# A change to a kernel

A Trainium2 kernel in Tile. Each change is traced through the code before it is run; then its result is given, and at the end why.

## The inputs

From the reference program:

~~~python
kernel_name = 'mk_decoder_postln_d1_seqx_r2_1d0daa'
~~~

The reference program's inputs, by name, type and shape:

~~~text
x: float32 [8, 224, 512]
ctx_768: float32 [8, 750, 384]
L0_attn_norm_w: float32 [512]
L0_attn_Wq: float32 [512, 1024]
L0_attn_Wkv: float32 [512, 2048]
L0_attn_Wo: float32 [1024, 512]
L0_attn_q_gamma: float32 [16, 64]
L0_attn_k_gamma: float32 [16, 64]
L0_xattn_Wq: float32 [512, 1024]
L0_xattn_Wk: float32 [384, 1024]
L0_xattn_Wv: float32 [384, 1024]
L0_xattn_Wo: float32 [1024, 512]
L0_xattn_bo: float32 [512]
L0_ffn_w_gate: float32 [2048, 512]
L0_ffn_w_up: float32 [2048, 512]
L0_ffn_w_down: float32 [512, 2048]
~~~

## The kernel

This version passes the check below. Parts that the changes do not touch are left out, as marked.

~~~python
from contextlib import ExitStack
from functools import partial
import concourse.bass as bass
import concourse.tile as tile
from concourse import mybir
from concourse._compat import with_exitstack
from concourse.masks import make_identity
F32 = mybir.dt.float32
BF16 = mybir.dt.bfloat16
AF = mybir.ActivationFunctionType
ALU = mybir.AluOpType
AX = mybir.AxisListType
# ... lines 13 to 19 left out
B, S, DIM = 8, 224, 512
SC, CD = 750, 384
HEADS, DH = 16, 64
INNER = HEADS * DH
HID = 2048
P = 128
Q32 = 32
KEYS = ((0, P), (P, S - P))
NT = len(KEYS)
NX = B * S // P
KD = DIM // P
KC = CD // P
NPAIR = HEADS // 2
CT = 125
NCT = SC // CT
HALF = SC // 2
NSUM = 5
QH = 4
NCHUNK = 4
CHUNK = DIM * HID // P // NCHUNK
PIECE = 1024
# ... lines 41 to 47 left out
def decoder_block(ctx: ExitStack, tc: tile.TileContext, a: dict, out: bass.AP):
# ... lines 49 to 64 left out
    ws = [wpool.tile([P, KD, INNER], F32, tag="w", name=n) for n in ("wq", "wk", "wv")]
# ... lines 66 to 69 left out
    norm_w = const.tile([P, KD, 1], F32, name="norm_w")
# ... lines 71 to 83 left out
    for i in range(4, NX // 2):
# ... lines 85 to 87 left out
    for i in range(NX // 2, NX):
        load_x(i)
    dram = ctx.enter_context(tc.tile_pool(name="dram", bufs=1, space=bass.MemoryType.DRAM))
    room = wpool.tile([P, KD * INNER], F32, tag="w", name="w_room")
# ... lines 92 to 119 left out
    room_steps = room_sums(0), room_sums(1)
# ... lines 121 to 129 left out
    def rsqrt(y, v):
        nc.gpsimd.tensor_tensor(
            y, v, mhalf.to_broadcast([P, v.shape[-1]]), ALU.pow
        )
    def statistics(y, mv, ve):
# ... lines 135 to 137 left out
        nc.vector.tensor_scalar(ve, mv[:, 1:2], LN_EPS, None, ALU.add)
    def layernorm(tiles):
        n = len(tiles)
        mv = stat.tile([P, n, 2], F32, tag=f"ln_mv{n}", name="ln_mv")
        ve = stat.tile([P, n, 1], F32, tag=f"ln_ve{n}", name="ln_ve")
        rs = stat.tile([P, n, 1], F32, tag=f"ln_rs{n}", name="ln_rs")
        for j, i in enumerate(tiles):
            statistics(x[i], mv[:, j, :], ve[:, j, :])
        rsqrt(rs[:, :, 0], ve[:, :, 0])
        def scale():
            for j, i in enumerate(tiles):
                nc.vector.tensor_scalar(
                    x[i], x[i], mv[:, j, 0:1], rs[:, j, :], ALU.subtract, ALU.mult
                )
        return scale
# ... lines 153 to 159 left out
    needs = [
        range(-(-S * b // P), -(-S * (b + 1) // P)) for b in range(B)
    ]
    completes = [range(S * b // P, S * (b + 1) // P) for b in range(B)]
# ... lines 164 to 171 left out
    def project_out(ps, oT, w, i, name, pairs=(0, NPAIR), mm=None):
        if pairs[0] == 0:
            mm = ps.tile([P, DIM], F32, tag="mm", name=name)
        c = i * P % (2 * S)
        n = min(P, 2 * S - c)
        for k in range(*pairs):
            for at, row, m in ((c, 0, n), (0, n, P - n)):
                if m:
                    nc.tensor.matmul(
                        mm[row : row + m, :],
                        lhsT=oT[:, k, at : at + m],
# ... lines 183 to 187 left out
    def half_products(product, a, b, sums_a, sums_b, dest, parts, acc, third=None, fill=None):
        def filling(n):
            for _ in range(n if fill else 0):
                fill.pop(0)()
        between = bool(fill)
        (a11, a12), (_, a22) = a
        (b11, _), (b21, b22) = b
# ... lines 195 to 220 left out
        if between:
            nc.gpsimd.tensor_tensor(c22, c22, u4, ALU.add)
            nc.scalar.copy(c11, z_)
            nc.gpsimd.tensor_tensor(c11, c11, m1, ALU.add)
        else:
            nc.gpsimd.tensor_tensor(c11, c11, m1, ALU.add)
            nc.gpsimd.tensor_tensor(c22, c22, u4, ALU.add)
# ... lines 228 to 231 left out
        nc.vector.tensor_tensor(c21, w_, u2, ALU.add)
# ... lines 233 to 237 left out
    G = 2 * S
    NG = B // 2
    NS = NG * NPAIR
    NB = S // Q32
    TAIL = G % P
    first = [-(-G * g // P) for g in range(NG + 1)]
    closed = [range(G * g // P, G * (g + 1) // P) for g in range(NG)]
    opened = [range(first[g], first[g + 1]) for g in range(NG)]
    with tc.tile_pool(name="a_sb", bufs=2) as sb, tc.tile_pool(
        name="a_mm", bufs=3, space=PSUM
    ) as ps_mm, tc.tile_pool(name="a_sc", bufs=2, space=PSUM) as ps_sc, tc.tile_pool(
        name="a_ov", bufs=1, space=PSUM
    ) as ps_ov, tc.manual_schedule(engines=ENGINES):
        xnT = sb.tile([P, KD, 2 * G], F32, name="xnT", bufs=1)
        rms = stat.tile([P, NX], F32, name="rms", bufs=1)
        rms_rs = stat.tile([P, NX], F32, name="rms_rs", bufs=1)
        sums_x = sb.tile([P, 4, KD // 2, S], F32, name="x_sums", bufs=1)
        work = room.rearrange("p (s i k n) -> p s i k n", s=4, i=4, n=P)
        sums_qk = dram.tile([P, NPAIR, 4, KD // 2, P], F32, name="qk_sums")
        trs, mms = {}, {}
        xn, qk, sq_qk, inv, v, oT, rcs = {}, {}, {}, {}, {}, {}, {}
# ... lines 259 to 261 left out
        def square(i):
            sq = sb.tile([P, DIM], BF16, name="sq_x", bufs=1)
            nc.scalar.activation(sq, x[i], AF.Square, accum_out=rms[:, i : i + 1])
        def rms_norms(i0, i1):
            r = rms[:, i0:i1]
            nc.vector.tensor_scalar(r, r, 1.0 / DIM, RMS_EPS, ALU.mult, ALU.add)
            rsqrt(rms_rs[:, i0:i1], r)
        def scale_x(i, eng=None):
            xn[i] = sb.tile([P, DIM], F32, name="xn")
            rs = rms_rs[:, i : i + 1]
            if eng is None:
                nc.scalar.activation(xn[i], x[i], AF.Identity, scale=rs)
            else:
                eng.tensor_scalar(xn[i], x[i], rs, None, ALU.mult)
        def transpose_xn(i):
            y = xn.pop(i)
            trs[i] = tr = ps_mm.tile([P, KD, P], F32, tag="mm", name="tr_x")
            for k in range(KD):
                nc.tensor.transpose(tr[:, k, :], y[:, k * P : (k + 1) * P], ident)
        def copy_xn(i):
            c = i * P % (2 * G)
            nc.vector.tensor_tensor(
                xnT[:, :, c : c + P], trs.pop(i), norm_w.to_broadcast([P, KD, P]),
                ALU.mult,
# ... lines 286 to 289 left out
        def block_qk(m, w, cols):
# ... lines 291 to 298 left out
            for k in range(KD):
                nc.tensor.matmul(
# ... lines 301 to 304 left out
                    stop=(k == KD - 1),
# ... lines 306 to 309 left out
        def sum_weights(hp, i):
            q, k = ([w[:, 2 * kh : 2 * kh + 2, hp * P : (hp + 1) * P] for kh in range(2)]
                for w in (wq, wk))
            t = [work[:, hp % 4, j] for j in range(4)]
            y, p, r = (
                (t[0], k[0], q[0]), (t[1], k[1], t[0]), (t[2], k[1], k[0]), (t[3], q[1], t[1]),
            )[i]
            nc.gpsimd.tensor_tensor(y, p, r, ALU.subtract)
            if i == 3:
                nc.sync.dma_start(out=sums_qk[:, hp], in_=work[:, hp % 4])
# ... lines 320 to 325 left out
        def sum_input(g, i):
            (a11, a12), (a21, a22) = input_blocks(g)
            t = [sums_x[:, j] for j in range(4)]
            y, p, q, op = (
                (t[0], a21, a22, ALU.add),
# ... lines 331 to 375 left out
        def head_norms(m):
            quarter = sb.tile([P, 4 * NB], F32, name="nm_q", bufs=1)
            nc.vector.tensor_reduce(
                quarter, sq_qk[m].rearrange("p w (b c) -> p (w b) c", c=Q32), AX.X, ALU.add,
                apply_transpose=True,
            )
            other = sb.tile([P, 4 * NB], F32, name="nm_o", bufs=1)
            for q in range(P // Q32):
                o = q ^ 1
                nc.vector.tensor_copy(
                    other[q * Q32 : (q + 1) * Q32], quarter[o * Q32 : (o + 1) * Q32]
                )
            nc.vector.tensor_tensor(quarter, quarter, other, ALU.add)
            nc.vector.tensor_scalar(quarter, quarter, 1e-24, None, ALU.max)
            inv[m] = sb.tile([P, 2, 2 * NB, 1], F32, name="nm_i")
            rsqrt(inv[m].rearrange("p w b o -> p (w b o)"), quarter)
        def scale_qk(m):
            rb, r = sq_qk.pop(m), inv.pop(m)
            for w in range(2):
                nc.vector.transpose(rb[:, w], r[:, w].to_broadcast([P, 2 * NB, Q32]))
            for w in range(2):
                nc.vector.scalar_tensor_tensor(
                    qk[m][:, w], qk[m][:, w], gscale[:, w, m % NPAIR, :], rb[:, w],
                    ALU.mult, ALU.mult,
                )
        def project_v(i, c):
            mm = ps_mm.tile([P, 512], F32, tag="mm", name="mm_v")
            at = i * P % (2 * G)
            for k in range(KD):
                nc.tensor.matmul(
# ... lines 406 to 409 left out
                    stop=(k == KD - 1),
# ... lines 411 to 415 left out
        def self_scores(m):
            qT, kT = qk[m][:, 0], qk[m][:, 1]
            scs = []
            for u in range(2):
                sc = ps_sc.tile([P, 2, 512], F32, tag="sc", name="sc_a")
                sc = sc[:, :, 0 : NT * S].rearrange("p j (t q) -> p j t q", t=NT)
                scs.append(sc)
                for kt, (k0, n) in enumerate(KEYS):
                    for j in range(2):
                        h0, c = j * DH, u * S
                        nc.tensor.matmul(
                            sc[:n, j, kt, :],
                            lhsT=kT[h0 : h0 + DH, c + k0 : c + k0 + n],
                            rhs=qT[h0 : h0 + DH, c : c + S],
# ... lines 430 to 433 left out
            for u in range(2):
                pr, sc = prs[u], scs[u]
                for y, f, by in ((sc, AF.Tanh, 1.0 / SOFTCLAMP), (pr, AF.Exp, SOFTCLAMP * SCALE)):
                    for kt, (_, n) in enumerate(KEYS):
                        calls.append(partial(
# ... lines 439 to 441 left out
        def inverse_sums(m):
            quarter = sb.tile([P, 2, 2, NB, NT, P // Q32], F32, name="sm_q", bufs=1)
            for u in range(2):
                nc.vector.tensor_reduce(
                    quarter[:, u, :, :, :, 0].rearrange("p j b t -> p j t b"),
                    prs[u].rearrange("p j t (b c) -> p j t b c", c=Q32),
                    AX.X, ALU.add, apply_transpose=True,
                )
                yield
            flat = quarter.rearrange("p u j b t g -> p (u j b t) g")
            for g in range(1, P // Q32):
                nc.vector.tensor_copy(
                    flat[:Q32, :, g], flat[g * Q32 : (g + 1) * Q32, :, 0]
                )
            tot = sb.tile([Q32, 2, 2, NB], F32, name="sm_t", bufs=1)
            nc.vector.tensor_reduce(
                tot.rearrange("p u j b -> p (u j b)"),
                quarter[:Q32].rearrange("p u j b t g -> p (u j b) (t g)"), AX.X, ALU.add,
            )
            isum = sb.tile([P, 2, 2 * NB, 1], F32, name="sm_i", bufs=1)
            for j in range(2):
                nc.vector.reciprocal(
                    isum[:Q32, j, :, 0].rearrange("p (u b) -> p u b", u=2), tot[:, :, j]
                )
            for g in range(1, P // Q32):
                nc.vector.tensor_copy(
                    isum[g * Q32 : (g + 1) * Q32, g // 2, :, 0],
                    isum[:Q32, g // 2, :, 0],
                )
            rcs[m] = sb.tile([P, 2, S], F32, name="rc_a", bufs=1)
            for j in range(2):
                half = slice(j * DH, (j + 1) * DH)
                nc.vector.transpose(
                    rcs[m][half].rearrange("p u q -> p (u q)"),
                    isum[half, j].to_broadcast([DH, 2 * NB, Q32]),
                )
            yield
        def self_values(m):
            g, hp = divmod(m, NPAIR)
            ov = ps_ov.tile([P, 2, 256], F32, name="ov_a")
            for u in range(2):
                vt, pr = v[2 * g + u, hp // 4], prs[u]
                for kt, (_, n) in enumerate(KEYS):
                    for j in range(2):
                        h0, c = j * DH, (2 * hp + j) % 8 * DH
                        nc.tensor.matmul(
                            ov[h0 : h0 + DH, u, :S],
                            lhsT=vt[:n, kt, c : c + DH],
# ... lines 490 to 493 left out
            ovs[m] = ov
        def weigh(m):
            g, hp = divmod(m, NPAIR)
            ov = ovs.pop(m)
            oT[m] = sb.tile([P, 2, S], F32, name="oT", bufs=14)
            nc.vector.tensor_tensor(oT[m], ov[:, :, :S], rcs.pop(m), ALU.mult)
            if g % 2 == 0:
                if hp == 0:
                    tails[g] = sb.tile([P, NPAIR, TAIL], F32, name="oT_tail", bufs=1)
                nc.gpsimd.tensor_copy(tails[g][:, hp, :], oT[m][:, 1, S - TAIL :])
        def self_output(g, i, hp0=0, hp1=NPAIR):
            if hp0 == 0:
                outs[i] = ps_mm.tile([P, DIM], F32, tag="mm", name="mm_o")
            mm = outs[i]
            at = i * P - g * G
            for hp in range(hp0, hp1):
                o = oT[g * NPAIR + hp].rearrange("p u q -> p (u q)")
# ... lines 511 to 524 left out
            nc.vector.tensor_tensor(x[i], mm, x[i], ALU.add)
            due.append(i)
        ctx_even = xw = None
        CTX = KC * SC + 4 * HALF
        contexts = {}
        def open_context(b, t):
            contexts[b] = (
                t[:, : KC * SC].rearrange("p (k r s) -> p k r s", k=KC, r=2),
                t[:, KC * SC :].rearrange("p (i s) -> p i s", i=4),
            )
        def load_context(b):
            nc.sync.dma_start(
                out=contexts[b][0].rearrange("p k r s -> p k (r s)"),
                in_=a["ctxT"][b].rearrange("(k p) s -> p k s", p=P),
            )
        def sum_context(b, i):
            c, s = contexts[b]
            y, p, q, op = (
                (s[:, 0], c[:, 0, 1], c[:, 1, 1], ALU.add),
                (s[:, 1], s[:, 0], c[:, 0, 0], ALU.subtract),
                (s[:, 2], c[:, 0, 0], c[:, 0, 1], ALU.subtract),
                (s[:, 3], c[:, 1, 0], s[:, 1], ALU.subtract),
            )[i]
            nc.gpsimd.tensor_tensor(y, p, q, op)
        def load_blocks(j, g):
            src = a[("xattn_Wk", "xattn_Wv")[j]].rearrange("(k p) n -> p k n", p=P)
            c = 2 * g * P
            nc.sync.dma_start(out=xw[:, j, 0:KC], in_=src[:, :, c : c + P])
            nc.sync.dma_start(
                out=xw[:, j, KC : KC + 2], in_=src[:, 1:KC, c + P : c + 2 * P]
            )
            nc.sync.dma_start(out=xw[:, j, KC + 2 :], in_=sums_w[:, j, g])
        tails, outs, due, scales, ovs = {}, {}, [], [], {}
# ... lines 558 to 560 left out
        for _ in range(20):
# ... lines 562 to 582 left out
        nc.vector.tensor_scalar(gscale, gam, 1.0, DH**0.5, ALU.add, ALU.mult)
        head_norms(0)
        for i in range(4):
# ... lines 586 to 588 left out
            sum_weights(2, i)
# ... lines 590 to 597 left out
        for m in range(NS):
            g, hp = divmod(m, NPAIR)
            ahead = opened[g + 1] if g + 1 < NG else ()
            if m > 0:
                self_values(m - 1)
            calls = self_scores(m)
            if m > 0:
                weigh(m - 1)
# ... lines 606 to 616 stand in the diff
                f()
            sums = inverse_sums(m)
            next(sums)
            if m + 1 < NS:
# ... lines 621 to 626 stand in the diff
            turned = ahead[hp - 2] if 2 <= hp < 2 + len(ahead) else None
            if turned is not None:
                transpose_xn(turned)
            if hp == 5 and ahead:
                if turned is not None:
                    copy_xn(turned)
                for i in range(4):
                    sum_input(g + 1, i)
# ... lines 635 to 640 left out
            if turned is not None and hp < 5:
# ... lines 642 to 644 left out
            scales.clear()
            for _ in sums:
                pass
# ... lines 648 to 654 left out
            if m == NPAIR - 1:
                stream = wpool.tile([P, 2, 7, KD // 2, P], F32, tag="w", name="w_slot")
                load_slot(m + 3)
                wo = load_w("attn_Wo", INNER // P, DIM)
# ... lines 659 to 663 left out
            if m == NS - 3:
                xw = wpool.tile([P, 2, KC + 2 + NSUM, P], F32, tag="w", name="xw")
                xwq = wpool.tile([P, KD, INNER], F32, tag="w", name="xattn_Wq")
                ctx_even = wpool.tile([P, CTX], F32, tag="w", name="ctx_even")
                open_context(0, ctx_even)
                load_context(0)
                load_blocks(0, 0)
# ... lines 671 to 673 left out
                load_blocks(1, 0)
            if m == NS - 1:
                for i in range(4):
                    sum_context(0, i)
        last = closed[NG - 1]
        for i in last[:2]:
            self_output(NG - 1, i, 0, NPAIR - 1)
        self_values(NS - 1)
        weigh(NS - 1)
        for i in last[:2]:
# ... lines 684 to 691 stand in the diff
    ternary = [dram.tile([P, NCHUNK, CHUNK], BF16, name=f"tern{i}") for i in range(3)]
    wdeq = const.tile([P, 3], F32, name="wdeq")
    rounder = const.tile([P, 1], F32, name="rounder")
    nc.vector.memset(rounder, ROUND)
    unrounder = const.tile([P, 1], F32, name="unrounder")
    nc.vector.memset(unrounder, -ROUND)
    ln_mv = const.tile([P, NX, 2], F32, name="ln_mvs")
    ln_ve = const.tile([P, NX, 1], F32, name="ln_ves")
    ln_rs = const.tile([P, NX, 1], F32, name="ln_rss")
    x_mx = const.tile([P, NX, 1], F32, name="x_mx")
    x_qs = const.tile([P, NX, 1], F32, name="x_qs")
    x_deq = const.tile([P, NX, 2], F32, name="x_deq")
    quant = ctx.enter_context(tc.tile_pool(name="quant", bufs=1, reuse_waits="tile"))
    xqTs = {}
    def roots(i0, i1):
        rsqrt(ln_rs[:, i0:i1, 0], ln_ve[:, i0:i1, 0])
    def normalise_x(i):
        nc.vector.tensor_scalar(
            x[i], x[i], ln_mv[:, i, 0:1], ln_rs[:, i, :], ALU.subtract, ALU.mult
        )
        nc.vector.tensor_reduce(
            x_mx[:, i, :], x[i], AX.X, ALU.max, apply_absolute_value=True
        )
    def row_scale(qs, mx):
        nc.vector.tensor_scalar(mx, mx, CLIP, None, ALU.max)
        nc.vector.reciprocal(qs, mx)
        nc.vector.tensor_scalar(qs, qs, 127.0, None, ALU.mult)
    def row_scales(i0, i1):
        mx = x_mx[:, i0:i1, 0]
        row_scale(x_qs[:, i0:i1, 0], mx)
        for j in range(2):
# ... lines 723 to 732 stand in the diff
    with tc.tile_pool(name="c_sb", bufs=2, reuse_waits="tile") as sb, tc.tile_pool(
        name="c_mm", bufs=7, space=PSUM, reuse_waits="tile"
    ) as ps_mm, tc.tile_pool(
        name="c_ov", bufs=1, space=PSUM, reuse_waits="tile"
    ) as ps_ov, tc.manual_schedule(engines=ENGINES):
        ctx_odd = sb.tile([P, CTX], F32, name="ctx_odd", bufs=1)
        for b in range(1, B):
            open_context(b, (ctx_even, ctx_odd)[b % 2])
        xwo = load_w("xattn_Wo", INNER // P, DIM)
        load_context(1)
        bo = sb.tile([P, DIM], F32, name="bo", bufs=1)
        nc.sync.dma_start(out=bo, in_=a["xattn_bo"].partition_broadcast(P))
        stage = sb.tile([P, 2, CHUNK], F32, name="w_stage", bufs=1)
# ... lines 746 to 752 stand in the diff
            name = ("w_gateT", "w_upT", "w_downT")[i]
            kk = (HID // P if i == 2 else KD) // NCHUNK
            nc.sync.dma_start(
                out=stage[:, s, :].rearrange("p (k n) -> p k n", k=kk),
                in_=a[name].rearrange("(k p) n -> p k n", p=P)[:, c * kk : (c + 1) * kk, :],
            )
        def weight_sum(i, c, s):
            nc.scalar.activation(
                stage[:, s, :], stage[:, s, :], AF.Abs, accum_out=parts[:, i, c : c + 1]
            )
        def weight_means():
            tot = ps_mm.tile([P, 3, NCHUNK], F32, tag="mm", name="w_tot")
            nc.tensor.matmul(
                tot.rearrange("p i c -> p (i c)"),
# ... lines 767 to 771 left out
            nc.vector.tensor_reduce(wmean, tot, AX.X, ALU.add)
            nc.vector.tensor_scalar(
                wmean, wmean, 1.0 / (DIM * HID), CLIP, ALU.mult, ALU.max
            )
            nc.vector.reciprocal(wscale, wmean)
            nc.vector.tensor_scalar(wdeq, wmean, 1.0 / 127.0, None, ALU.mult)
        def weight_round(i, c, s, h):
            piece = stage[:, s, h * PIECE : (h + 1) * PIECE]
# ... lines 780 to 785 left out
        def weight_store(i, c, s, h):
            piece = stage[:, s, h * PIECE : (h + 1) * PIECE]
            w = sb.tile([P, PIECE], BF16, name="w_t", bufs=1)
            nc.scalar.activation(w, piece, AF.Identity, bias=unrounder)
            nc.sync.dma_start(
                out=ternary[i][:, c, h * PIECE : (h + 1) * PIECE], in_=w
            )
        def load_ternary(i, k, n):
            w = wpool.tile([P, k, n], BF16, tag="w", name=f"ternary{i}")
            nc.sync.dma_start(
                out=w.rearrange("p k n -> p (k n)"),
                in_=ternary[i].rearrange("p c n -> p (c n)"),
            )
            return w
        def weight_steps():
            chunks = [(i, c) for i in range(3) for c in range(NCHUNK)]
            stage_chunk(*chunks[0], 0)
            for n, (i, c) in enumerate(chunks):
# ... lines 804 to 806 left out
                acts.append(partial(weight_sum, i, c, n % 2))
# ... lines 808 to 811 left out
            for n, (i, c) in enumerate(chunks):
                for h in range(CHUNK // PIECE):
# ... lines 814 to 819 left out
                    acts.append(lambda at=before: late.append(weight_round(*at)))
            yield
            weight_store(*before)
        def transpose_x(b):
            for i in needs[b]:
                tr = ps_mm.tile([P, KD, P], F32, tag="mm", name="tr_x1")
                for k in range(KD):
                    nc.tensor.transpose(
                        tr[:, k, :], x[i][:, k * P : (k + 1) * P], ident
                    )
                for pb, c, at, n in pieces(i):
                    if pb not in xT:
                        xT[pb] = sb.tile([P, KD, S], F32, name="xT")
                    nc.scalar.copy(xT[pb][:, :, c : c + n], tr[:, :, at : at + n])
        VN = QH * DH
        def products_kv(b, j, product, dest):
            c, sums = contexts[b]
            b11, b21, b31, b22, b32, t1, t2, t3, t4n, dif = (
                xw[:, j, i] for i in range(KC + 2 + NSUM)
            )
            like = lambda t: shaped(t, j)
            part = lambda name: like(sb.tile([P, HALF + 9], F32, name=name, bufs=1))
            return half_products(
                product,
                [[c[:, k, r] for k in range(2)] for r in range(2)],
                ((b11, None), (b21, b22)),
                [sums[:, i] for i in range(4)],
                (t1, t2, t3, t4n),
                dest,
                [part(n) for n in ("cm1", "cu2", "cu4")],
                [
                    like(ps_mm.tile([P, 512], F32, tag="mm", name=f"{'kv'[j]}_{n}"))
                    for n in ("x", "z", "w")
                ],
                (c[:, 2, 0], c[:, 2, 1], b31, b32, dif),
            )
        def shaped(t, j):
            if j == 0:
                return t[:, :HALF]
            return t[:CT, : NCT // 2 * P].rearrange("p (t n) -> p t n", n=P)
        def key_product(mm, c, w, start):
# ... lines 861 to 863 left out
        def value_product(mm, c, w, start):
            for t in range(NCT // 2):
                nc.tensor.matmul(
                    mm[:, t, :], lhsT=c[:, t * CT : (t + 1) * CT], rhs=w,
                    start=start and t == 0, stop=True, skip_group_check=True,
                )
        def queries(xT, hp):
            qT = sb.tile([P, S], F32, name="cqT")
            mm = ps_mm.tile([P, S], F32, tag="mm", name="mm_q")
            for k in range(KD):
                nc.tensor.matmul(
                    mm,
                    lhsT=xwq[:, k, hp * P : (hp + 1) * P],
                    rhs=xT[:, k, :],
                    start=(k == 0),
                    stop=(k == KD - 1),
# ... lines 880 to 888 stand in the diff
                    for j in range(2)
                ]
                for i in range(2):
                    ct = 2 * c2 + i
                    for j in range(2):
                        h0 = j * DH
                        nc.tensor.matmul(
                            sc[j][:, i, :],
                            lhsT=kT[h0 : h0 + DH, ct * CT : (ct + 1) * CT],
                            rhs=qT[h0 : h0 + DH, :],
                            start=True,
                            stop=True,
                        )
                for j in range(2):
                    nc.scalar.copy(pT[:, j, 2 * c2 : 2 * c2 + 2, :], sc[j])
                    if c2 > 0:
                        nc.vector.tensor_tensor(
                            m2[:, j], sc[j], pT[:, j, 0:2, :] if c2 == 1 else m2[:, j],
                            ALU.max,
                        )
# ... lines 909 to 940 stand in the diff
                    lo, hi = 1, 3
                elif last:
                    lo, hi = (0, 1) if g == 1 else (3, 4)
                own = slice(lo, hi)
                nc.vector.tensor_copy(
# ... lines 946 to 960 stand in the diff
                    pT[:, j],
                    nm[:CT, j]
                    .rearrange("p (o q) -> p o q", o=1)
# ... lines 964 to 996 stand in the diff
            )
        def cross_add(i):
            nc.gpsimd.tensor_tensor(x[i], x[i], bo, ALU.add)
            nc.vector.tensor_tensor(x[i], outs.pop(i), x[i], ALU.add)
            statistics(x[i], ln_mv[:, i, :], ln_ve[:, i, :])
# ... lines 1002 to 1099 stand in the diff
    ) as ps_mm, tc.tile_pool(
        name="f_dn", bufs=2, space=PSUM, reuse_waits="tile"
    ) as ps_dn, tc.manual_schedule(engines=ENGINES):
        hs, mhs, hqs, dns, deqs = {}, {}, {}, {}, {}
        NC = HID // 512
        END = NX - 1
        def gate_up(i, c):
            if c == 0:
                hs[i] = sb.tile([P, HID], F32, name="h")
                mhs[i] = stat.tile([P, NC], F32, name="mh_c")
            cols = slice(c * 512, (c + 1) * 512)
            acc = []
            for w in (wg, wu):
                mm = ps_mm.tile([P, 512], F32, tag="mm", name="mm_f")
                for k in range(KD):
                    nc.tensor.matmul(
# ... lines 1116 to 1119 left out
                        stop=(k == KD - 1),
                    )
                acc.append(mm)
            gate = sb.tile([P, 512], F32, name="gate", bufs=3)
            nc.scalar.activation(gate, acc[0], AF.Silu, scale=x_deq[:, i, 0:1])
            nc.vector.scalar_tensor_tensor(
                hs[i][:, cols], acc[1], x_deq[:, i, 1:2], gate, ALU.mult, ALU.mult
            )
            if i == END:
                nc.vector.tensor_reduce(
                    mhs[i][:, c : c + 1], hs[i][:, cols], AX.X, ALU.max,
                    apply_absolute_value=True,
                )
        def scale_h(i):
            mh = stat.tile([P, 1], F32, name="mh")
            nc.vector.tensor_reduce(
                mh, mhs[i] if i == END else hs[i], AX.X, ALU.max,
# ... lines 1137 to 1141 left out
            nc.vector.tensor_scalar(deq, wdeq[:, 2:3], mh, None, ALU.mult)
            deqs[i] = qs, deq
        HALF_H = HID // 2
        def round_h(i):
            h, (qs, _) = hs[i], deqs[i]
            q = hqs[i] = sb.tile([P, HID], BF16, name="hq_q")
            for part in (slice(0, HALF_H), slice(HALF_H, HID)):
# ... lines 1149 to 1157 left out
        def quantise_h(i):
            h, q = hs.pop(i), hqs[i]
# ... lines 1160 to 1162 left out
            hqT = sb.tile([P, HID // P, P], BF16, name="hqT", bufs=4)
            nc.sync.dma_start_transpose(out=hqT, in_=q)
            hqs[i] = hqT
        def quantise_end():
            h, (qs, _) = hs[END], deqs[END]
            q = hqs[END] = sb.tile([P, HID], BF16, name="hq_q")
# ... lines 1169 to 1171 left out
            nc.vector.tensor_scalar(
                h[:, :HALF_H], h[:, :HALF_H], qs, ROUND, ALU.mult, ALU.add
            )
            for part in (slice(0, HALF_H), slice(HALF_H, HID)):
# ... lines 1176 to 1178 left out
        def transpose_end():
            q = hqs[END]
            hqs[END] = hqT = sb.tile([P, HID // P, P], BF16, name="hqT", bufs=4)
# ... lines 1182 to 1187 left out
        def contract(i, parts=1):
            hqT = hqs.pop(i)
            n = DIM // parts
            dns[i] = [
# ... lines 1192 to 1194 left out
                for _ in range(parts)
            ]
            for c, dn in enumerate(dns[i]):
                for k in range(HID // P):
                    nc.tensor.matmul(
                        dn,
                        lhsT=hqT[:, k, :],
                        rhs=wd[:, k, c * n : (c + 1) * n],
                        start=(k == 0),
                        stop=(k == HID // P - 1),
                    )
        groups = ((0, 6), (6, 9), (9, 12), (12, END), (END, NX))
        ready = []
        def add(i):
            _, deq = deqs.pop(i)
            nc.vector.scalar_tensor_tensor(
                x[i], dns.pop(i)[0], deq, x[i], ALU.mult, ALU.add
            )
            statistics(x[i], ln_mv[:, i, :], ln_ve[:, i, :])
            for i0, i1 in groups:
                if i == i1 - 1:
                    roots(i0, i1)
                    ready.extend(range(i0, i1))
        def store(eng, n):
            for i in ready[:n]:
                eng.tensor_scalar(
                    x[i], x[i], ln_mv[:, i, 0:1], ln_rs[:, i, :], ALU.subtract, ALU.mult
# ... lines 1222 to 1224 left out
        def finish_end():
            _, deq = deqs.pop(END)
            halves = [x[END][:, c : c + DIM // 2] for c in range(0, DIM, DIM // 2)]
            st = stat.tile([P, 2, 6], F32, name="ln_st2", bufs=1)
            for c, (y, dn) in enumerate(zip(halves, dns.pop(END))):
                nc.vector.scalar_tensor_tensor(y, dn, deq, y, ALU.mult, ALU.add)
# ... lines 1231 to 1233 left out
            nc.vector.tensor_scalar(ln_ve[:, END, :], mv[:, 1:2], LN_EPS, None, ALU.add)
            rsqrt(rs, ln_ve[:, END, :])
            store(nc.vector, 1)
            for c, y in enumerate(halves):
                nc.vector.tensor_scalar(
                    y, y, mv[:, 0:1], rs, ALU.subtract, ALU.mult
                )
                nc.sync.dma_start(
                    out=x_out[END * P :, c * DIM // 2 : (c + 1) * DIM // 2], in_=y
                )
        LAG = 3
        for i in range(NX):
# ... lines 1246 to 1252 stand in the diff
                    round_h(i - 1)
                    quantise_h(i - 1)
                    store(nc.gpsimd, 3 if i > 10 else 2)
            scale_h(i)
            if i - LAG >= 0:
                contract(i - LAG)
            if i == 1:
                roots(NX - 3, NX)
            if i == 2:
                for t in range(NX - 3, NX):
                    normalise_x(t)
                row_scales(NX - 3, NX)
        quantise_end()
        contract(NX - 3)
        add(NX - 4)
        transpose_end()
        contract(NX - 2)
        add(NX - 3)
        store(nc.vector, 3)
        contract(END, 2)
        add(NX - 2)
# ... lines 1274 to 1278 left out
):
# ... lines 1280 to 1308 left out
    out = nc.dram_tensor("out", (B, S, DIM), F32, kind="ExternalOutput").ap()
# ... lines 1310 to 1313 left out
~~~

## The check

Each version is built for the chip and then run in the instruction-level simulator with its race detector on. The run must end, and the outputs must be finite and agree with the reference within bounds. A version can fail by a data race, a semaphore race, a deadlock, NaN or inf, wrong values, a read of memory that it has not written, or a refusal by the build. The simulator fills memory that was never written with NaN and refuses most reads of bytes that still belong to an earlier tile. Tile gives a tile its slot at its first write; tiles of one tag take their slots in the order in which the code first writes them, while other ready work may be reordered; a deadlock over slots is found when the kernel is built.

## Change 1, to the kernel above

~~~diff
--- before.py
+++ after.py
@@ -606,11 +606,6 @@
             for i in due:
                 scales.append(layernorm([i]))
             due.clear()
-            if m < NPAIR - 1:
-                for i in range(4):
-                    sum_weights((m + 3) % NPAIR, i)
-            for _ in range({10: 1, 11: 1, 12: 1, 13: 2, 15: 1, 16: 1, 17: 1, 18: 2}.get(m, 0)):
-                next(room_steps[m // 15])
             products = products_qk(m + 2, calls) if m + 2 < NS else iter(())
             next(products, None)
             for f in calls:
@@ -621,6 +616,11 @@
                 scale_qk(m + 1)
             for _ in products:
                 pass
+            if m < NPAIR - 1:
+                for i in range(4):
+                    sum_weights((m + 3) % NPAIR, i)
+            for _ in range({10: 1, 11: 1, 12: 1, 13: 2, 15: 1, 16: 1, 17: 1, 18: 2}.get(m, 0)):
+                next(room_steps[m // 15])
             next(sums)
             if m + 2 < NS:
                 square_qk(m + 2)
@@ -684,8 +684,8 @@
             self_output(NG - 1, i, NPAIR - 1)
         for i in last[2:]:
             self_output(NG - 1, i)
-        for i in due:
-            layernorm([i])()
+        for f in [layernorm([i]) for i in due]:
+            f()
     wmean = const.tile([P, 3], F32, name="wmean")
     wscale = const.tile([P, 3], F32, name="wscale")
     parts = const.tile([P, 3, NCHUNK], F32, name="w_parts")
@@ -723,10 +723,8 @@
             nc.vector.tensor_scalar(
                 x_deq[:, i0:i1, j], mx, wdeq[:, j : j + 1], None, ALU.mult
             )
-    def quantise_x(i):
-        r = quant.tile([P, DIM], F32, name="xq_r")
+    def quantise_x(i, r, q):
         nc.scalar.activation(r, x[i], AF.Identity, bias=rounder, scale=x_qs[:, i, :])
-        q = quant.tile([P, DIM], BF16, name="xq_q")
         nc.scalar.activation(q, r, AF.Identity, bias=unrounder)
         xqTs[i] = quant.tile([P, KD, P], BF16, name="xqT", bufs=3)
         nc.sync.dma_start_transpose(out=xqTs[i], in_=q)
@@ -746,7 +744,7 @@
         oT = sb.tile([P, NPAIR, 2 * S], F32, name="coT", bufs=1)
         mx = sb.tile([P, 2, S], F32, name="cmx", bufs=1)
         nc.vector.memset(mx, -3.0e38)
-        csm = sb.tile([P, 2, S], F32, name="csm", bufs=1)
+        csm = sb.tile([P, 2, 2, S], F32, name="csm", bufs=1)
         nc.vector.memset(csm, 0.0)
         xT = {}
         def stage_chunk(i, c, s):
@@ -880,9 +878,9 @@
                 )
             nc.scalar.activation(qT, mm, AF.Identity, scale=SCALE)
             return qT
-        def scores(kT, qT):
+        def scores(kT, qT, quarter):
             pT = sb.tile([CT, 2, NCT, S], F32, name="cpT")
-            m2 = sb.tile([CT, 2, 2, S], F32, name="cm2", bufs=1)
+            m2 = sb.tile([P, 2, 2, S], F32, tag="cm2", name="cm2", bufs=1)[:CT]
             for c2 in range(NCT // 2):
                 sc = [
                     ps_mm.tile([CT, 2, S], F32, tag="mm", name=f"sc_c{j}")
@@ -909,32 +907,41 @@
             nc.vector.tensor_tensor(
                 mx[:CT], m2[:, :, 0, :], m2[:, :, 1, :], ALU.max
             )
+            nc.vector.tensor_reduce(
+                quarter, mx.rearrange("p j (b c) -> p (j b) c", c=Q32), AX.X, ALU.max,
+                apply_transpose=True,
+            )
             return pT
-        def across(first, last):
-            kinds = slice(1 if last else 0, 1 if first else 2)
-            quarter = sb.tile([P, 2, 2 * NB], F32, name="mx_r", bufs=1)
-            for k, y, op in ((0, mx, ALU.max), (1, csm, ALU.add))[kinds]:
+        def across(quarter, first, last):
+            kinds = slice(2 if last else 0, 2 if first else 4)
+            if not first:
                 nc.vector.tensor_reduce(
-                    quarter[:, k], y.rearrange("p j (b c) -> p (j b) c", c=Q32), AX.X, op,
+                    quarter[:, 2:].rearrange("p u n -> p (u n)"),
+                    csm.rearrange("p u j (b c) -> p (u j b) c", c=Q32), AX.X, ALU.add,
                     apply_transpose=True,
                 )
-            side = sb.tile([Q32, 2, 2 * NB, P // Q32], F32, name="mx_s", bufs=1)
+            side = sb.tile([Q32, 4, 2 * NB, P // Q32], F32, name="mx_s", bufs=1)
             for g in range(P // Q32):
                 nc.vector.tensor_copy(
                     side[:, kinds, :, g], quarter[g * Q32 : (g + 1) * Q32, kinds]
                 )
-            res = sb.tile([P, 4, NB, 1], F32, name="mx_n")
+            res = sb.tile([P, 4, 2 * NB, 1], F32, name="mx_n", bufs=1)
             if not last:
                 nc.vector.tensor_reduce(
-                    res[:Q32, 1:3, :, 0].rearrange("p j b -> p (j b)"), side[:, 0], AX.X,
-                    ALU.max, negate=True,
+                    res[:Q32, 1:3, :, 0].rearrange("p u n -> p (u n)"),
+                    side[:, 0:2].rearrange("p u n g -> p (u n) g"), AX.X, ALU.max,
+                    negate=True,
                 )
             if not first:
-                tot = sb.tile([Q32, 2, NB], F32, name="mx_t", bufs=1)
+                tot = sb.tile([Q32, 2, 2, NB], F32, name="mx_t", bufs=1)
                 nc.vector.tensor_reduce(
-                    tot.rearrange("p j b -> p (j b)"), side[:, 1], AX.X, ALU.add
-                )
-                nc.vector.reciprocal(res[:Q32, 0:4:3, :, 0], tot)
+                    tot.rearrange("p u j b -> p (u j b)"),
+                    side[:, 2:4].rearrange("p u n g -> p (u n) g"), AX.X, ALU.add,
+                )
+                for j in range(2):
+                    nc.vector.reciprocal(
+                        res[:Q32, 3 * j, :, 0].rearrange("p (u b) -> p u b", u=2), tot[:, :, j]
+                    )
             for g in range(1, P // Q32):
                 lo, hi = (0, 3) if g == 1 else (1, 4)
                 if first:
@@ -946,15 +953,14 @@
                     res[g * Q32 : (g + 1) * Q32, own, :, 0], res[:Q32, own, :, 0]
                 )
             return res
-        def negated_maxima(res):
+        def negated_maxima(res, u):
             nm = ps_mm.tile([P, 2, S], F32, tag="mm", name="mx_b")
             nc.vector.transpose(
                 nm.rearrange("p j q -> p (j q)"),
-                res[:, 1:3].rearrange("p j b o -> p (j b) o").to_broadcast([P, 2 * NB, Q32]),
+                res[:, 1 + u].to_broadcast([P, 2 * NB, Q32]),
             )
             return nm
-        def exponentials(pT, nm):
-            psum = csm[:CT]
+        def less_maxima(pT, nm):
             for j in range(2):
                 nc.vector.tensor_tensor(
                     pT[:, j],
@@ -964,33 +970,41 @@
                     .to_broadcast([CT, NCT, S]),
                     ALU.add,
                 )
+        def exponentials(pT, u):
+            psum = csm[:CT, u]
+            for j in range(2):
                 nc.scalar.activation(pT[:, j], pT[:, j], AF.Exp)
                 half = sb.tile([CT, NCT // 2, S], F32, name="csh", bufs=1)
                 nc.gpsimd.tensor_tensor(half, pT[:, j, 0:3], pT[:, j, 3:6], ALU.add)
                 nc.gpsimd.tensor_tensor(psum[:, j], half[:, 0], half[:, 1], ALU.add)
                 nc.gpsimd.tensor_tensor(psum[:, j], psum[:, j], half[:, 2], ALU.add)
-        def weighted(hp, pT, v):
-            ov = ps_ov.tile([P, S], F32, name="ov_c")
-            for ct in range(NCT):
-                for j in range(2):
-                    h0, hq = j * DH, (2 * hp + j) % QH
-                    nc.tensor.matmul(
-                        ov[h0 : h0 + DH, :],
-                        lhsT=v[:, ct, hq * DH : (hq + 1) * DH],
-                        rhs=pT[:, j, ct, :],
-                        start=(ct == 0),
-                        stop=(ct == NCT - 1),
-                    )
+        def weighted(d, pTs, v):
+            ov = ps_ov.tile([P, 2, 256], F32, name="ov_c")
+            for u in range(2):
+                for ct in range(NCT):
+                    for j in range(2):
+                        h0, hq = j * DH, 2 * u + j
+                        nc.tensor.matmul(
+                            ov[h0 : h0 + DH, u, :S],
+                            lhsT=v[:, ct, hq * DH : (hq + 1) * DH],
+                            rhs=pTs[u][:, j, ct, :],
+                            start=(ct == 0),
+                            stop=(ct == NCT - 1),
+                        )
             return ov
-        def normalise(b, hp, ov, res):
-            rc = sb.tile([P, S], F32, name="rc_c", bufs=1)
+        def normalise(d, ov, res):
+            b, hp = units[2 * d]
+            rc = sb.tile([P, 2, 2, S], F32, tag="cm2", name="rc_c", bufs=1)[:, 0]
             for j in range(2):
                 half = slice(j * DH, (j + 1) * DH)
                 nc.vector.transpose(
-                    rc[half], res[half, 3 * j].to_broadcast([DH, NB, Q32])
+                    rc[half].rearrange("p u q -> p (u q)"),
+                    res[half, 3 * j].to_broadcast([DH, 2 * NB, Q32]),
                 )
             c = b % 2 * S
-            nc.vector.tensor_tensor(oT[:, hp, c : c + S], ov, rc, ALU.mult)
+            nc.vector.tensor_tensor(
+                oT[:, hp : hp + 2, c : c + S], ov[:, :, :S], rc, ALU.mult
+            )
         def cross_project(i, k0, k1):
             outs[i] = project_out(
                 ps_mm, oT, xwo, i, "mm_co", (k0, k1), outs.get(i)
@@ -1002,98 +1016,128 @@
         def cross_finish(i):
             cross_project(i, 0, NPAIR)
             cross_add(i)
+        def quantise_first(i):
+            quantise_x(
+                i,
+                sb.tile([P, 2, 2, S], F32, tag="cm2", name="xq_r", bufs=1)
+                .rearrange("p i j q -> p (i j q)")[:, :DIM],
+                sb.tile([P, PIECE], BF16, tag="w_t", name="xq_q", bufs=1)[:, :DIM],
+            )
         norm_at = {}
-        for n, i0, i1 in ((4 * NPAIR + 2, 0, 7), (7 * NPAIR + 1, 7, NX - 3)):
+        for n, i0, i1 in ((4 * NPAIR + 4, 0, 7), (7 * NPAIR + 2, 7, NX - 3)):
             norm_at[n] = (roots, i0, i1)
             for i in range(i0, i1):
                 norm_at[n + 1 + i - i0] = (normalise_x, i)
             norm_at[n + 1 + i1 - i0] = (row_scales, i0, i1)
-        norm_at[6 * NPAIR] = (quantise_x, 0)
-        norm_at[6 * NPAIR + 1] = (quantise_x, 1)
+        norm_at[6 * NPAIR] = (quantise_first, 0)
+        norm_at[6 * NPAIR + 2] = (quantise_first, 1)
         units = [(b, hp) for b in range(B) for hp in range(NPAIR)]
+        ND = len(units) // 2
         steps = weight_steps()
-        kq, vs, outs = {}, {}, {}
+        outs = {}
         late, acts, spare = [], [], []
-        def turn_products(n):
-            if n % 2:
-                d = (n + 1) // 2
-                if d >= len(units) // 2:
-                    return iter(())
-                kT = sb.tile([P, 2, SC], F32, name="ckT", bufs=1)
-                for i in range(2):
-                    kq[n + 1 + i] = kT[:, i]
-                return products_kv(
-                    units[n + 1][0], 0, key_product,
-                    lambda r, c: kT[:, c, r * HALF : (r + 1) * HALF],
-                )
-            v = vs[n // 2] = sb.tile([CT, NCT, VN], F32, name="cv", bufs=1)
-            return products_kv(
-                units[n][0], 1, value_product,
+        VN = QH * DH
+        def turn_keys(d):
+            kT = sb.tile([P, 2, SC], F32, name="ckT", bufs=1)
+            return kT, products_kv(
+                units[2 * d][0], 0, key_product,
+                lambda r, c: kT[:, c, r * HALF : (r + 1) * HALF],
+            )
+        def turn_values(d):
+            v = sb.tile([CT, NCT, VN], F32, name="cv", bufs=1)
+            return v, products_kv(
+                units[2 * d][0], 1, value_product,
                 lambda r, c: v[
                     :, r * NCT // 2 : (r + 1) * NCT // 2, c * P : (c + 1) * P
                 ],
             )
-        VN = QH * DH
-        END_U = len(units) - 1
-        qTs = {}
-        transpose_x(0)
-        for n in range(-1, len(units)):
-            if n >= 0:
-                b, hp = units[n]
-                pT = scores(kq.pop(n), qTs.pop(n))
-                res = across(n == 0, False)
-                nm = negated_maxima(res)
-                norm = norm_at.get(n)
-                if hp != NPAIR - 2 and (norm is None or norm[0] is not roots):
-                    next(steps, None)
-            if n >= 1:
-                ov = weighted(units[n - 1][1], got, vs[(n - 1) // 2])
-            products = turn_products(n)
-            next(products, None)
+        def turn_queries(d, u):
+            b, hp = units[2 * d + u]
+            return queries(xT[b], hp)
+        def weight_step():
+            next(steps, None)
             for f in acts:
                 f()
             acts.clear()
-            if n < END_U:
-                nb, nhp = units[n + 1]
-                qTs[n + 1] = queries(xT[nb], nhp)
-            if n >= 0:
-                exponentials(pT, nm)
-                got = pT
-                if hp == NPAIR - 2 and b + 1 < B:
-                    transpose_x(b + 1)
-            for _ in products:
+        transpose_x(0)
+        kT, keys = turn_keys(0)
+        for _ in keys:
+            pass
+        load_blocks(0, 1)
+        qTs = [turn_queries(0, u) for u in range(2)]
+        for d in range(ND):
+            b, hp = units[2 * d]
+            more = d + 1 < ND
+            if d > 0:
+                ov = weighted(d - 1, pTs, v)
+            quarter = sb.tile([P, 4, 2 * NB], F32, name="mx_r", bufs=1)
+            pTs = [scores(kT[:, u], qTs[u], quarter[:, u]) for u in range(2)]
+            res = across(quarter, d == 0, False)
+            qTs = []
+            if more:
+                qTs.append(turn_queries(d + 1, 0))
+            v, values = turn_values(d)
+            next(values)
+            nm = negated_maxima(res, 0)
+            if more:
+                qTs.append(turn_queries(d + 1, 1))
+            less_maxima(pTs[0], nm)
+            exponentials(pTs[0], 0)
+            for _ in values:
                 pass
-            if n >= 1:
-                normalise(*units[n - 1], ov, res)
-            if n < END_U - 1:
-                d = (n + 1) // 2 + 1
-                if d < len(units) // 2:
-                    load_blocks((n + 1) % 2, d % (NPAIR // 2))
-            if n >= 0:
-                if hp == NPAIR - 2 and b + 2 < B:
-                    load_context(b + 2)
-                if 2 <= hp < 6 and b + 1 < B:
-                    sum_context(b + 1, hp - 2)
+            if more:
+                load_blocks(1, (d + 1) % (NPAIR // 2))
+            if d > 0:
+                normalise(d - 1, ov, res)
             for f in late:
                 f()
             late.clear()
-            if n >= 0 and norm is not None:
-                norm[0](*norm[1:])
-            if n >= 1 and units[n - 1][1] == NPAIR - 1:
-                spare.extend(i for i in completes[units[n - 1][0]] if i != NX - 3)
+            if more:
+                kT, keys = turn_keys(d + 1)
+                next(keys)
+            nm = negated_maxima(res, 1)
+            less_maxima(pTs[1], nm)
+            exponentials(pTs[1], 1)
+            if more:
+                for _ in keys:
+                    pass
+                if d + 2 < ND:
+                    load_blocks(0, (d + 2) % (NPAIR // 2))
+            if hp == NPAIR - 4 and b + 1 < B:
+                transpose_x(b + 1)
+            if hp == NPAIR - 2 and b + 2 < B:
+                load_context(b + 2)
+            if hp in (2, 4) and b + 1 < B:
+                for i in range(2):
+                    sum_context(b + 1, hp - 2 + i)
+            weight_step()
+            for n in (2 * d, 2 * d + 1):
+                if n in norm_at:
+                    norm_at[n][0](*norm_at[n][1:])
+            if d > 0 and units[2 * d - 1][1] == NPAIR - 1:
+                spare.extend(i for i in completes[units[2 * d - 1][0]] if i != NX - 3)
             if spare:
                 cross_finish(spare.pop(0))
-            if n == END_U - 1:
-                wg = load_ternary(0, KD, HID)
-                wu = load_ternary(1, KD, HID)
-                wd = load_ternary(2, HID // P, DIM)
+                for f in late:
+                    f()
+                late.clear()
+                weight_step()
+        for _ in steps:
+            for f in acts + late:
+                f()
+            acts.clear()
+            late.clear()
+        wg = load_ternary(0, KD, HID)
+        wu = load_ternary(1, KD, HID)
+        wd = load_ternary(2, HID // P, DIM)
         cross_finish(NX - 3)
-        cross_project(NX - 2, 0, NPAIR - 1)
-        ov = weighted(units[END_U][1], got, vs[END_U // 2])
-        normalise(*units[END_U], ov, across(False, True))
-        cross_project(NX - 1, 0, NPAIR - 1)
+        cross_project(NX - 2, 0, NPAIR - 2)
+        cross_project(NX - 1, 0, NPAIR - 2)
+        ov = weighted(ND - 1, pTs, v)
+        quarter = sb.tile([P, 4, 2 * NB], F32, name="mx_r", bufs=1)
+        normalise(ND - 1, ov, across(quarter, False, True))
         for i in (NX - 2, NX - 1):
-            cross_project(i, NPAIR - 1, NPAIR)
+            cross_project(i, NPAIR - 2, NPAIR)
             cross_add(i)
     with tc.tile_pool(name="f_sb", bufs=2, reuse_waits="tile") as sb, tc.tile_pool(
         name="f_mm", bufs=6, space=PSUM, reuse_waits="tile"
@@ -1246,7 +1290,11 @@
             for c in range(NC):
                 gate_up(i, c)
                 if c == 0 and i + 2 < NX:
-                    quantise_x(i + 2)
+                    quantise_x(
+                        i + 2,
+                        sb.tile([P, DIM], F32, name="xq_r", bufs=1),
+                        sb.tile([P, DIM], BF16, name="xq_q", bufs=1),
+                    )
                 if c == 1 and i - LAG - 1 >= 0:
                     add(i - LAG - 1)
                 if c == 2 and i >= 1:
~~~

### Trace

1. Hunks in diff order.
- Self loop: `sum_weights` and the `room_steps` advance move after the product drain.
- Tail: all `layernorm([i])` calls run before any scale call. Tags `ln_mv1`, `ln_ve1`, `ln_rs1`.
- `quantise_x` takes `r, q`; the `quant` pool loses two tiles.
- `csm` becomes [P,2,2,S]. `scores` takes `quarter`; `m2` is a [:CT] view of tag `cm2`.
- `across`, `weighted`, `normalise` handle a pair of units; `negated_maxima`, `less_maxima`, `exponentials` handle one unit per call. `ov_c` is [P,2,256]; `rc_c` joins tag `cm2`.
- `quantise_first` uses tags `cm2` and `w_t`. `norm_at` indices change, and the main loop runs over `d` in 0..31.
- The FFN passes its own `xq_r`, `xq_q`.

2. Does a product read weight sums too early? At m=0, `products_qk(2)` is fed by the earlier `sum_weights(2, i)`, and m=0 then makes pair 3 for m=1. At m=5 and m=6 the sums of pairs 0 and 1 are made, for products 8 and 9 at m=6 and m=7. `work[:, hp % 4]` at m=3 takes pair 6 in slot 2, last needed for pair 2 at m=0. Room steps stay at m=10..18, while `load_blocks` first reads `sums_w` at m=29. The order holds.

3. Could the tail layernorms exhaust `stat`? `closed[3]` is range(10,14), so `due` holds four tiles and four `ln_mv1` tiles are live before the first scale. With fewer than four slots the DVE order would deadlock. The pool's count is left out. In the FFN, `deqs` holds i-3..i, four live tiles, but the line giving that tile's slots is also left out. This stays an open risk.

4. `scores` shapes. Partitions 125..127 of `mx` keep -3.0e38. The reduce gives 2*7=14 values per partition into `quarter[:, u]`. `mx` is rewritten by u=1 after the u=0 reduce, both on DVE under Tile dependencies. `m2` is first written at c2=1 before it is used as input at c2=2.

5. `across` by hand.
- d=0: kinds = 0:2, `csm` is not reduced, and `res[:Q32, 1:3]` is 28 values from `side[:, 0:2]`. Copies take 1:3.
- d=5: kinds = 0:4; 28 sums go to `quarter[:, 2:]`. `tot` is (u,j,b), and the reciprocals put (u b) into rows 0 and 3. g=1 copies 0:3; g=2,3 copy 1:4. `normalise` reads row 0 on partitions 0..63 and row 3 on 64..127, all written.
- Last: kinds = 2:4, and the copies are row 0 for g=1 and row 3 for g=2,3. Only `quarter[:, 2:]` is read, and it was just written.

6. Are the sums those of d-1? `across` at d reads `csm` before `exponentials(pTs[0], 0)` overwrites `csm[:CT, 0]`. Rows 125..127 remain zero from the memset. Both halves are read before either is rewritten.

7. `weighted`: 2*256*4 = 2048 bytes, one bank; c_mm 7 + c_ov 1 = 8 banks. With `start=(ct == 0)` at u=1 the bits of the bank in those quadrants are cleared. The Trainium skill's PSUM page says only bits, not data, are cleared, and the u=0 group is already complete. j=0 and j=1 lie in different quadrants. `hq = 2 * u + j` equals the old (2*hp+j)%4 for an even first hp.

8. Slots in the main loop.
- `cpT` has two: `weighted(d - 1, pTs, v)` is issued before `scores` of d writes them.
- `cv` has one: the same call precedes `turn_values(d)`.
- `ckT` has one: `scores` of d precedes `turn_keys(d + 1)`.
- `cqT` has two: both are read in `scores` before the new queries.
- `ov_c` is read by `normalise(d - 1, ...)` before the next `weighted`.
- `cm2`: m2, m2, rc, and sometimes xq_r, each finished by instructions issued before the next is written.
- PSUM tag `mm`: at most x, z, w, one nm and one query are open, five of seven. No cycle appears.

9. `xT` has two slots, and tile 3 straddles batches 1 and 2, so `transpose_x(1)` opens xT[2]. It runs at hp=4 (d=2), after queries for (0,6) and (0,7) were issued. xT[0] has no later reader. At d=3, queries of batch 1 find xT[1] complete.

10. Blocks and contexts. Keys 0 use xw[:,0] g=0, then g=1 is loaded. At d=0 values use xw[:,1] g=0, then g=1; keys 1, then (0,2). At d=30 no further key block is loaded. `sum_context` makes i=0,1 at hp=2 and 2,3 at hp=4, before keys of b+1 at hp=6. `load_context(b + 2)` follows the last `values` of b. These are tracked by Tile.

11. `oT` columns. Straddling tile 10 is finished at d=28; batch 7 first overwrites the odd columns at d=29. Tile 11 lies wholly in batch 6, whose even columns stay. At the end pairs 0..5 of batch 7 are normalised (d-1=30), matching `NPAIR - 2`.

12. `norm_at`. Tiles 5 and 6 are added at d=16 and 17; roots(0,7) is n=36, d=18. Scales come at n=44, quantising at n=48 and 50. Tile 10 is added at d=28; roots(7,11) is n=58, d=29, and scales n=63.

13. Weight steps. There are 32 calls plus 11 with `cross_finish`, 43 in all. The generator has 12 sum chunks and 24 pieces plus a few yields, near 38, though its yield lines are partly left out. The drain `for f in acts + late` would drop entries that the lambda appends to `late`, since the list is formed first and then cleared. That matters only if steps remain. With about 38 the drain is empty, and by d=22 some 31 calls have passed, so `wdeq` is ready. Each `late` entry is run before the next `weight_step`.

14. Space. The c phase gains 1792 bytes (`csm`) and some 550 (`mx_r`, `mx_s`), and loses 896 (`rc_c`) and 3072 (`quant`). The FFN trade is even. `xq_r` is 896 columns cut to 512, which is legal.

15. Weighing. No fault follows from the printed lines. The open risks are the four live `ln_mv1` tiles, which would deadlock first, and the lossy drain if the generator is longer than 43 steps. The riskiest new access is the `csm` reuse, closed by `across` preceding `exponentials`. The forecast is a pass.

Verdict before the run: it passes the check (chance of passing: 80 in 100).

### Result

The version passed the check. It also gave the right result on a Trainium2 chip.

## Why change 1 passed

A near version read memory that it had not written, or went out of bounds:

~~~text
RuntimeError: Attempt to read data for sbuf tensor ln_ves_4013 (id: 562) accessed memory that's partially uninitialized
~~~

From that version to this one:

~~~diff
--- before.py
+++ after.py
@@ -1025,5 +1025,5 @@
             )
         norm_at = {}
-        for n, i0, i1 in ((4 * NPAIR + 2, 0, 7), (7 * NPAIR + 1, 7, NX - 3)):
+        for n, i0, i1 in ((4 * NPAIR + 4, 0, 7), (7 * NPAIR + 2, 7, NX - 3)):
             norm_at[n] = (roots, i0, i1)
             for i in range(i0, i1):
~~~

The most breakable place is when `roots` runs. It reads `ln_ve[:, i0:i1, 0]`, and before the FFN each column is written only by `statistics` in `cross_add`.

The new loop takes two units per trip and pops one tile per trip, while `norm_at` is still keyed by unit. `norm_at` is served before `cross_finish(spare.pop(0))`. Tiles 5 and 6 enter `spare` at d=16 and finish at d=16 and d=17. `4 * NPAIR + 4` = 36 puts `roots(0, 7)` at d=18, one trip after tile 6. Tile 10 finishes at d=28; `7 * NPAIR + 2` = 58 puts `roots(7, 11)` at d=29.

The near version kept 34 and 57, which are d=17 and d=28. Each `roots` then precedes, in the same trip, the `cross_finish` of tile 6 or tile 10. Hence "partially uninitialized" on `ln_ves`: likely column 6, met first, though the message names no column. In the old kernel tile 6 finished at n=33 and tile 10 at n=56, so 34 and 57 were late enough.

The deciding rule comes from code and message: a read issued before its first writer finds unwritten bytes. Tile orders recorded accesses and cannot supply a later write.

The trace in hindsight. Step 12 decided it: tile 6 at d=17 against `roots` at d=18, tile 10 at d=28 against d=29. It did not say that `norm_at` is served before `cross_finish` in a trip, which is why equality would fail, and step 15 named `csm` as the riskiest access instead. Recounted: 32 plus 11 calls make 43, and 31 have passed by d=22. Step 3 rested on the left-out `stat` slot counts, step 13 on left-out yields. The pass settles that no slot deadlock arises and that the drain loses nothing that matters.

To carry over. When a loop is regrouped to take two old steps per trip but a schedule stays keyed by the old index, recompute for every keyed entry the trip of its last producer, and check which of the two is issued first within a trip.
